# A change to a kernel

A Trainium2 kernel in raw Bass. Each change is traced through the code before it is run; then its result is given, and at the end why.

## The inputs

From the reference program:

~~~python
kernel_name = 'mk_gps_d2_gnn_r32_fb1e00'
~~~

The reference program's inputs, by name, type and shape:

~~~text
x: float32 [625, 512]
src: int32 [10000]
dst: int32 [10000]
L0_gnn_t0: float32 [1]
L0_gnn_mw1_0: float32 [512, 1024]
L0_gnn_mb1_0: float32 [1024]
L0_gnn_mlg_0: float32 [1024]
L0_gnn_mlb_0: float32 [1024]
L0_gnn_mw2_0: float32 [1024, 512]
L0_gnn_mb2_0: float32 [512]
L0_gnn_t1: float32 [1]
L0_gnn_mw1_1: float32 [512, 1024]
L0_gnn_mb1_1: float32 [1024]
L0_gnn_mlg_1: float32 [1024]
L0_gnn_mlb_1: float32 [1024]
L0_gnn_mw2_1: float32 [1024, 512]
L0_gnn_mb2_1: float32 [512]
L0_gnn_t2: float32 [1]
L0_gnn_mw1_2: float32 [512, 1024]
L0_gnn_mb1_2: float32 [1024]
L0_gnn_mlg_2: float32 [1024]
L0_gnn_mlb_2: float32 [1024]
L0_gnn_mw2_2: float32 [1024, 512]
L0_gnn_mb2_2: float32 [512]
L0_gnn_lng_1: float32 [512]
L0_gnn_lnb_1: float32 [512]
L0_gnn_lng_2: float32 [512]
L0_gnn_lnb_2: float32 [512]
L0_gnn_cw: float32 [1536, 512]
L0_gnn_cb: float32 [512]
L0_mix_qkv_w: float32 [512, 1536]
L0_mix_qkv_b: float32 [1536]
L0_mix_ln_g: float32 [512]
L0_mix_ln_b: float32 [512]
L0_mix_out_w: float32 [512, 512]
L0_mix_out_b: float32 [512]
L0_ffn_Wg: float32 [512, 8]
L0_ffn_W1: float32 [8, 512, 64]
L0_ffn_b1: float32 [8, 64]
L0_ffn_W2: float32 [8, 64, 512]
L0_ffn_b2: float32 [8, 512]
L1_gnn_W_e: float32 [8, 512, 64]
L1_gnn_W_r: float32 [8, 512, 64]
L1_gnn_a: float32 [8, 320]
L1_mix_W_qkv: float32 [1536, 512]
L1_mix_b_qkv: float32 [1536]
L1_mix_W_out: float32 [512, 512]
L1_mix_b_out: float32 [512]
L1_ffn_Wg: float32 [512, 8]
L1_ffn_bg: float32 [8]
L1_ffn_W1: float32 [8, 512, 64]
L1_ffn_b1: float32 [8, 64]
L1_ffn_W2: float32 [8, 64, 512]
L1_ffn_b2: float32 [8, 512]
L1_ffn_Ws1: float32 [512, 64]
L1_ffn_bs1: float32 [64]
L1_ffn_Ws2: float32 [64, 512]
L1_ffn_bs2: float32 [512]
~~~

## The kernel

This version passes the check below. Parts that the changes do not touch are left out, as marked.

~~~python
from contextlib import ExitStack
import concourse.bass as bass
from concourse import mybir
F32 = mybir.dt.float32
F16 = mybir.dt.float16
F32R = mybir.dt.float32r
I32 = mybir.dt.int32
U32 = mybir.dt.uint32
ALU = mybir.AluOpType
ACT = mybir.ActivationFunctionType
AX_X = mybir.AxisListType.X
RMAX = bass.bass_isa.ReduceOp.max
N, E, D = 625, 10000, 512
P = 125
NT = N // P
ET = E // P
KC = D // 128
HID = 2 * D
HC = HID // 128
H, HD = 8, 64
LAYERS = 3
ONE_HOTS = 8
TURNS = ET // 2
GATHERS = 4
SCORES = 8
HX = HD + 2
NP = 640
HEADROOM = 64.0
ARENA = 40500
HALF = 2 * ((N + 3) // 4)
PACK = 4096.0
CHUNKS = [(0, 3), (3, 6), (6, 10)]
# ... lines 33 to 38 stand in the diff
LN_EPS = 1e-5
PI = 3.141592653589793
WX = D + HD + H
WIDE = 96
WP = D + WIDE
HW = 4 * WIDE
ROWS = [("mb1_0", HID), ("mb1_1", HID), ("mb1_2", HID), ("mb2_0", D), ("mb2_1", D), ("mb2_2", D),
        ("lng_1", D), ("lnb_1", D), ("lng_2", D), ("lnb_2", D), ("qkv_b", 3 * D), ("out_b", D),
        ("cb", D), ("f0_b1", D), ("v_b", D), ("b_out", D), ("f1_b", WX), ("a_abs", D),
        ("a_src", D), ("a_dst", D), ("a_dif", D), ("t", LAYERS)]
COLS = [("mlg_0", HC), ("mlb_0", HC), ("mlg_1", HC), ("mlb_1", HC), ("mlg_2", HC), ("mlb_2", HC),
        ("ln_g", KC), ("ln_b", KC), ("q_b", KC), ("k_b", KC), ("a_prd", KC), ("a_difT", KC)]
def offsets(parts):
    at, out = 0, {}
    for name, n in parts:
        out[name] = (at, n)
        at += n
    return out, at
# ... lines 57 to 63 stand in the diff
KEYS_TURNED = (24, 25, 26, 27)
CONTEXT = 29
ATTENDED = (30, 31, 32, 33)
ROWS_TURNED = (32, 33, 34, 35, 36, 37, 38, 39)
PROJECTED = (34, 36, 38, TURNS, TURNS + 1)
SCORED = 6
TURNED = 3
def psum_jobs():
    jobs = [(("xnT", 0, i), "act") for i in range(NT)]
    jobs += [((name, i), "dve") for name in ("qk", "v") for i in range(NT)]
    for l in range(LAYERS):
        for j in range(KC):
            jobs += [(("den", l, j), "dve"), (("num", l, j), "dve")]
        if l == 0:
            jobs += [(("kv",), "dve")]
            jobs += lagged(lambda i: [(("qfT", i), "act")], lambda i: [(("mo", i), "dve")],
                           lambda i: [(("moT", i), "act")], lambda i: [(("mw", i), "dve")])
        jobs += lagged(lambda i: [(("u", l, i), "dve")], lambda i: [(("gT", l, i), "act")],
                       lambda i: [(("y", l, i), "dve")])
        jobs += [(("yT", l, i), "act") for i in range(NT)]
        jobs += lagged(lambda i: [(("cw", l, i), "dve")], lambda i: [],
                       lambda i: [(("xnT", 1, i), "act")] if l + 1 == LAYERS else [])
    jobs += [(("f0", i), "dve") for i in range(NT)]
    jobs += lagged(lambda i: [(("f0T", i), "act")], lambda i: [(("f0o", i), "dve")],
                   lambda i: [], lambda i: [(("xnT", 2, i), "act")])
    jobs += [(("hre", i), "dve") for i in range(NT)]
    for e in range(PROJECTED[-1] + 1):
        for turns, name, who in ((KEYS, "kT", "act"), (QUERIES, "qT", "act"),
                                 (VALUES, "v1", "dve"), (KEYS_TURNED, "kn", "act"),
                                 ((CONTEXT,), "ctx", "dve"), (ATTENDED, "oT", "act"),
                                 (ROWS_TURNED, "rT", "act"), (PROJECTED, "y1", "dve")):
            if e in turns:
                jobs += [((name, turns.index(e)) if name != "ctx" else (name,), who)]
    for g in range(NT * H + LAG):
        if g < NT * H:
            jobs += [(("pair", g // H, g % H), "dve")]
        if g >= LAG:
            i, h = divmod(g - LAG, H)
            jobs += [(("exT", i, h), "act")]
    jobs += [(("xnT", 3, i), "act") for i in range(NT)]
    jobs += [(("f1", i), "dve") for i in range(NT)]
    jobs += lagged(lambda i: [(("f1T", i), "act")], lambda i: [(("f1o", i), "dve")])
    return jobs
def lagged(*steps):
    out = []
    for i in range(NT + len(steps) - 1):
        for n, step in enumerate(steps):
            if 0 <= i - n < NT:
                out += step(i - n) or []
    return out
class PsumRing:
    SLOTS = 4
    def __init__(self, psum, filled, emptied):
        self.psum, self.filled_sem, self.emptied_sem = psum, filled, emptied
        self.place, self.nth, count = {}, [], {"act": 0, "dve": 0}
        self.at, self.before, last = [], [], {}
        for k, (name, who) in enumerate(psum_jobs()):
# ... lines 121 to 128 stand in the diff
    def slot(self, name):
        return self.psum[self.at[self.place[name]]]
    def claim(self, pe, name):
        before = self.before[self.place[name]]
        if before is not None:
            who, n = self.nth[before]
            pe.wait_ge(self.emptied_sem[who], n)
        return self.slot(name)
    def filled(self, last_matmul):
        last_matmul.then_inc(self.filled_sem, 1)
    def wait_filled(self, eng, name):
        eng.wait_ge(self.filled_sem, self.place[name] + 1)
        return self.slot(name)
    def emptied(self, last_read, name):
        last_read.then_inc(self.emptied_sem[self.nth[self.place[name]][0]], 1)
    def wait_emptied(self, eng, name):
        who, n = self.nth[self.place[name]]
        eng.wait_ge(self.emptied_sem[who], n)
class Steps:
    def __init__(self, eng, sem):
        self.eng, self.sem, self.n = eng, sem, 0
    def did(self, ins):
        ins.then_inc(self.sem, 1)
        self.n += 1
        return self.n
    def wait(self, n=None):
        self.eng.wait_ge(self.sem, self.n if n is None else n)
def build_gps(nc, a, out):
    with ExitStack() as ctx:
        with nc.sbuf_tensor("arena", [128, ARENA], F32) as arena:
            pass
        rounded = {}
        for at, end, name in ((0, 13824, None), (13824, 18944, "ex_low"), (18944, 29184, None),
                              (29184, 34304, "high_0"), (34304, 39424, "high_1"),
                              (39424, ARENA, None)):
            rounded[name] = ctx.enter_context(
# ... lines 165 to 168 left out
        def sig(name):
            if name not in signals:
                signals[name] = ctx.enter_context(nc.semaphore(name))
            return signals[name]
        ps = ctx.enter_context(nc.psum_tensor("ps", [128, 4096], F32))
        ring = PsumRing([ps[:, 1024 * s:1024 * (s + 1)] for s in range(4)], sig("psum_filled"),
                        {"act": sig("scalar_emptied"), "dve": sig("vector_emptied")})
# ... lines 176 to 233 left out
        high_0, high_1, low = (
# ... lines 235 to 237 left out
        ex_low, exm_low = low[:, 0], low[:, 1]
# ... lines 239 to 258 left out
        kv = view(11776, H * (HD + 1) + WIDE - HD - 1)
# ... lines 260 to 264 left out
        va = view(36864, NT * H * (HD + 1) + WIDE - HD - 1, parts=P)
# ... lines 266 to 279 left out
        hea = view(11144, NT * H * (HD + 1) + WIDE - HD - 1, parts=P)
        hrx = view(36800, NT * H * HX, parts=P).rearrange("p (i h e) -> p i h e", i=NT, h=H)
        hr_high, hr_low = low[:, 0], low[:, 1]
# ... lines 283 to 306 left out
        DT = N * H
# ... lines 308 to 313 left out
        otmp = view(13784, D, parts=P)
# ... lines 315 to 340 left out
        smax = small[0:P, 744:744 + 24].rearrange("p (k h) -> p k h", h=H)
        rden = small[0:P, 952:960]
# ... lines 343 to 346 left out
        def across_banks(n):
            return slice(512 - n // 2, 512 - n // 2 + n)
# ... lines 349 to 352 left out
        def _(sp):
# ... lines 354 to 371 left out
            for n in range(2):
                for i in range(NP // 128):
                    load(pairs_by_src[n][128 * i:128 * (i + 1), :]
                         .rearrange("p (k d) -> p k d", d=200),
                         fill[:, :].unsqueeze(1).to_broadcast([128, H * N // 200, 200]), "pairs_filled")
# ... lines 377 to 432 left out
            for i in range(NT):
                if i == 2:
                    ring.wait_emptied(sp, ("y1", NT - 1))
                if i >= 3:
                    ring.wait_emptied(sp, ("pair", i - 3, H - 1))
                rows = slice(P * i, P * i + 128)
                load(pt[i % 3], pairs_by_src[0][rows, :], f"pairs_loaded_{i % 3}")
                for b in range(2):
                    if i >= 1:
                        sp.wait_ge(sig("merged"), H * (i - 1) + 4 * (b + 1))
                    half = slice(DT // 2 * b, DT // 2 * (b + 1))
                    load(stage[:, half], pairs_by_src[1][rows, half], f"stage_loaded_{b}")
            sp.wait_ge(sig("merged"), NT * H)
# ... lines 446 to 455 left out
        def _(pool):
# ... lines 457 to 491 left out
            for i in range(NT):
                pool.wait_ge(sig("xn_ready"), i + 1)
                st.did(pool.tensor_scalar(exm[:, i, :], xn[:, i, :], 0.0, 1e-7, ALU.max, ALU.add))
# ... lines 495 to 506 left out
            for i in range(NT):
                pool.wait_ge(sig("square_sums"), i + 1)
                pool.tensor_tensor(rn[:, 2 * H * i:2 * H * (i + 1)],
                                   nrm2[:, 2 * H * i:2 * H * (i + 1)],
                                   minus_half[:, 0:1].to_broadcast([P, 2 * H]),
# ... lines 512 to 520 left out
                if l + 1 < LAYERS:
                    largest_exponent(l + 1)
                    leave_exm_low(l + 1)
            rsqrt_ln(2 * NT)
            pool.iota(edge_iota32, pattern=[[1, N]], base=0, channel_multiplier=0,
                      allow_small_or_imprecise_dtypes=True).then_inc(sig("edge_iota_ready"), 1)
            for i in range(NT):
                pool.wait_ge(sig("hr_high_ready"), i + 1)
                pool.tensor_tensor(hr_low[:, i, :].rearrange("p (h e) -> p h e", h=H),
                                   hrx[:, i, :, 0:HD],
                                   hr_high[:, i, :].bitcast(F32)
                                   .rearrange("p (h e) -> p h e", h=H),
                                   ALU.subtract).then_inc(sig("hr_low_ready"), 1)
            pool.wait_ge(sig("table_stored"), 32 * NT)
            pool.wait_ge(sig("pairs_filled"), 16 * 2 * (NP // 128))
            def gather(g):
                for rows, ends in ((gs, srci), (gd, dsti)):
                    pool.indirect_dma_start(
                        out=rows[:, g % GATHERS, :], out_offset=None, in_=table,
                        in_offset=bass.IndirectOffsetOnAxis(ap=ends[:, 2 * g:2 * g + 1], axis=0)
                    ).then_inc(sig(f"gathered_{g % GATHERS}"), 16)
            def scatter(g, n):
                t = 2 * g + n
                pool.wait_ge(sig("product_scored" if n else "gather_scored"), g + 1)
                if g:
                    pool.wait_ge(sig(f"scattered_{n}"), 16 * g)
                pool.indirect_dma_start(
                    out=pairs[n], out_offset=bass.IndirectOffsetOnAxis(
                        ap=pairi[:, t:t + 1], axis=0),
                    in_=sc[:, t % SCORES, :], in_offset=None
                ).then_inc(sig(f"scattered_{n}"), 16)
            pool.wait_ge(sig("tmp_free"), 1)
            pool.wait_ge(sig("spare_loaded"), 32)
            for g in range(GATHERS):
                gather(g)
            for g in range(TURNS):
                scatter(g, 0)
# ... lines 558 to 572 stand in the diff
            def turn(name, src_of, widths, at_of=None):
                slot = ring.claim(pe, name)
                for k, n in enumerate(widths):
                    at = at_of(k)
                    src = src_of(k)
                    rows = src.shape[0]
                    last = pe.transpose(slot[0:n, at:at + rows], src, ident[0:rows, 0:rows])
                ring.filled(last)
            def product(slot, m, lhsT_of, rhs_of, ks, n, extra=None):
                for lo in range(0, n, 512):
                    hi = min(lo + 512, n)
                    for k in range(ks):
                        last = mm(slot[0:m, lo:hi], lhsT_of(k), rhs_of(k)[:, lo:hi],
                                  start=(k == 0), stop=(k == ks - 1))
                return last
            def halves_product(slot, m, lhsT_of, rhs_of, ks, n):
                at, cut = across_banks(n).start, n // 2
                for lo, hi in ((0, cut), (cut, n)):
                    for k in range(ks):
                        last = mm(slot[0:m, at + lo:at + hi], lhsT_of(k), rhs_of(k)[:, lo:hi],
                                  start=(k == 0), stop=(k == ks - 1))
                return last
            def nodes(t, i):
                return lambda k: t[:, k, P * i:P * (i + 1)]
            pe.wait_ge(sig("zeros_ready"), 1)
            for n, (lo, hi) in enumerate(CHUNKS):
                if n:
                    pe.wait_ge(sig("raw_copied"), n)
                for i in range(NT):
                    mm(ps[0:P, 512 * i:512 * i + HALF], iota16z[:, 0:P], iota16z[:, 0:HALF],
                       start=True, stop=False, skip_group_check=True)
                with pe.Fori(lo, hi) as it:
                    for k in range(ONE_HOTS):
                        pe.wait_ge(sig("one_hots_ready"),
                                   it * (3 * ONE_HOTS // 2) + k + 1 + k // 2 + 1)
                        if k % 2:
                            pe.wait_ge(sig("scalar_hots_ready"),
                                       it * (ONE_HOTS // 2) + (k + 1) // 2)
                        for i in range(NT):
                            last = mm(ps[0:P, 512 * i:512 * i + HALF],
# ... lines 613 to 615 left out
                        last.then_inc(sig("one_hots_used"), 1)
# ... lines 617 to 632 left out
            def head_at(h):
                return 512 * (h // 4) + WIDE * (h % 4)
            def mix0():
# ... lines 636 to 638 left out
                for h in range(H):
                    at = head_at(h)
                    for i in range(NT):
                        v0 = (HD + 1) * (H * i + h)
                        last = mm(slot[:, at:at + WIDE], kf[:, i, 128 * h:128 * (h + 1)],
                                  va[:, v0:v0 + WIDE], start=(i == 0), stop=(i == NT - 1),
                                  skip_group_check=True)
                ring.filled(last)
# ... lines 647 to 650 left out
                def attend(i):
# ... lines 652 to 654 left out
                    for h in range(H):
                        at = head_at(h)
                        last = mm(slot[0:P, at:at + WIDE], qfT[:, i % 2, P * h:P * (h + 1)],
                                  kv[:, (HD + 1) * h:(HD + 1) * h + WIDE], start=True, stop=True,
                                  skip_group_check=True)
                    ring.filled(last)
# ... lines 661 to 670 left out
            for l in range(LAYERS):
# ... lines 672 to 675 left out
                for j in range(KC):
                    for n, (name, low) in enumerate((("den", ex_low), ("num", exm_low))):
                        slot = ring.claim(pe, (name, l, j))
                        for b in range(2):
                            for part in (high[l][:, n], low):
                                for i in range(NT):
                                    last = mm(slot[:, 512 * b:512 * b + HALF],
                                              part[:, i, 128 * j:128 * (j + 1)],
                                              counts[:, i, HALF * b:HALF * (b + 1)],
                                              start=(part is not low and i == 0),
                                              stop=(part is low and i == NT - 1))
                        ring.filled(last)
# ... lines 688 to 691 left out
                def widen(i):
                    slot = ring.claim(pe, ("u", l, i))
                    for k in range(KC):
                        if i == 0:
                            pe.wait_ge(sig("hT_ready"), KC * l + k + 1)
                        for lo in range(0, HID, 512):
                            last = mm(slot[0:P, lo:lo + 512], nodes(hT, i)(k),
                                      w1[:, k, lo:lo + 512], start=(k == 0), stop=(k == KC - 1))
                    ring.filled(last)
# ... lines 701 to 747 left out
            turned, product_at = ring.psum[2], ring.psum[3]
            def edge_turn(e):
# ... lines 750 to 752 left out
                for i in range(NT):
                    last = mm(turned[0:P, 128 * i:128 * i + P],
                              edge_hots[e % 2][:, 1, P * i:P * (i + 1)],
                              minus_ident, start=True, stop=True)
                last.then_inc(sig("edge_turned"), 1)
            def edge_product(e):
# ... lines 759 to 762 left out
                for part in (hr_high, hr_low):
                    for i in range(NT):
                        last = mm(product_at[0:P, at:at + D], hotsT[e % 2][:, i, :],
                                  part[:, i, :], start=(part is hr_high and i == 0),
                                  stop=(part is hr_low and i == NT - 1))
                last.then_inc(sig("edge_product"), 1)
# ... lines 769 to 779 left out
            def context():
# ... lines 781 to 783 left out
                for j in range(KC):
                    for i in range(NT):
                        last = mm(slot[:, 128 * j:128 * (j + 1)], kn[:, i, 128 * j:128 * (j + 1)],
                                  v1[:, i, 128 * j:128 * (j + 1)], start=(i == 0),
                                  stop=(i == NT - 1), skip_group_check=True)
                ring.filled(last)
# ... lines 790 to 829 left out
            sums = ring.psum[3]
            for g in range(NT * H + LAG + TURNED_LAG):
                i, h = divmod(g, H)
                if i < NT:
                    slot = ring.claim(pe, ("pair", i, h))
                    ring.filled(halves_product(slot, P, lambda k: lhsx[:, h, P * i:P * (i + 1)],
                                               lambda k: rhsx[:, h, :], 1, N))
                i, h = divmod(g - LAG, H)
                if 0 <= i < NT:
                    pe.wait_ge(sig("pair_weighted"), i * H + h + 1)
                    turn(("exT", i, h), lambda k: S[:, (g - LAG) % SCORED, P * k:P * (k + 1)], [P] * NT,
                         lambda k: 128 * k)
                i, h = divmod(g - LAG - TURNED_LAG, H)
                if 0 <= i < NT:
                    ring.wait_emptied(pe, ("exT", i, h))
                    if i and h % 4 == 0:
                        pe.wait_ge(sig("sums_used"), 2 * i - 1 + h // 4)
                    at = head_at(h)
                    for k in range(NT):
                        v0 = (HD + 1) * (H * k + h)
                        last = mm(sums[0:P, at:at + WIDE],
                                  exTh[:, (i * H + h) % TURNED, P * k:P * (k + 1)],
                                  hea[:, v0:v0 + WIDE], start=(k == 0), stop=(k == NT - 1),
                                  skip_group_check=True)
                    last.then_inc(sig("head_summed"), 1)
            pe.wait_ge(sig("sums_used"), 2 * NT)
# ... lines 856 to 876 left out
        def _(act):
            st = Steps(act, sig("scalar_step"))
            def copy(dst, src):
                return act.activation(dst, src, ACT.Copy)
# ... lines 881 to 887 left out
            def one_hots(it, k):
                static = isinstance(it, int) and it == 0
                t = slice(k, k + 1) if static else bass.ds(it * ONE_HOTS + k, 1)
# ... lines 891 to 895 left out
                act.activation(one_hot[:, k, 1, 0:HALF], far[:, k // 2, 0:HALF], ACT.Relu,
                               scale=neg_dstw[:, t], bias=dstw[:, t])\
# ... lines 898 to 910 left out
            def high_of_exm(l):
                for i in range(NT):
                    act.wait_ge(sig("exm_ready"), NT * l + i + 1)
                    act.activation(high[l][:, 1, i, :], exm[:, i, :], ACT.Copy)\
                       .then_inc(sig("exm_high"), 1)
            def copy_counts(n):
# ... lines 917 to 919 left out
                act.activation(raw, ps[0:P, 0:512 * NT].rearrange("p (i n) -> p i n", i=NT)
                               [:, :, 0:HALF], ACT.Copy).then_inc(sig("raw_copied"), 1)
# ... lines 922 to 944 left out
            def halves_tanh(s):
                for i in range(NT):
# ... lines 947 to 950 left out
                    act.activation(t, t, ACT.Tanh, scale=20.0).then_inc(sig("tanh_done"), 1)
            def angles(f, s, name):
                for i in range(NT):
# ... lines 954 to 958 left out
                    act.activation(o[:, :, 0, :], t, ACT.Sin, scale=PI / 4, bias=PI / 2)\
                       .then_inc(sig(name), 1)
                    act.activation(o[:, :, 1, :], t, ACT.Sin, scale=PI / 4)\
# ... lines 962 to 986 left out
            def mo_turned(i):
# ... lines 988 to 990 left out
                for k in range(KC):
                    last = act.activation(moT[:, i % 2, P * k:P * (k + 1)],
                                          slot[:, P * k:P * (k + 1)], ACT.Identity,
                                          scale=col("ln_g", k), bias=col("ln_b", k))
                ring.emptied(last, ("moT", i))
            act.wait_ge(sig("cols_loaded"), 32)
            lagged(q_turned, lambda i: None, mo_turned)
            for l in range(LAYERS):
                for i in range(NT):
                    slot = ring.wait_filled(act, ("gT", l, i))
                    for k in range(HC):
                        at = four_to_bank(k)
                        last = act.activation(gT[:, k, P * i:P * (i + 1)], slot[:, at:at + P],
                                              ACT.Relu, scale=col(f"mlg_{l}", k),
                                              bias=col(f"mlb_{l}", k))
                    ring.emptied(last, ("gT", l, i))
# ... lines 1007 to 1028 left out
            for i in range(NT):
                slot = ring.wait_filled(act, ("hre", i))
                act.activation(hrx[:, i, :, 0:HD],
                               slot[0:P, D:2 * D].rearrange("p (h e) -> p h e", h=H), ACT.Copy)\
                   .then_inc(sig("hr_copied"), 1)
                act.activation(hr_high[:, i, :], slot[0:P, D:2 * D], ACT.Copy)\
                   .then_inc(sig("hr_high_ready"), 1)
            def edge_turned(e):
# ... lines 1037 to 1039 left out
                act.activation(hotsT[e % 2], ring.psum[2][0:P, 0:128 * NT]
                               .rearrange("p (i n) -> p i n", i=NT)[:, :, 0:P], ACT.Copy)\
# ... lines 1042 to 1044 left out
                ring.emptied(act.activation(dst[:, j, :], slot[:, across_banks(N)], ACT.Identity,
                                            bias=col(bias, j)), (name, j))
            def k_exponential(j):
                act.wait_ge(sig("kmax_ready"), j + 1)
                act.activation(ek[:, j, :], ek[:, j, :], ACT.Exp, bias=kmax[:, j:j + 1],
                               accum_out=ksum[:, j:j + 1]).then_inc(sig("ek_ready"), 1)
            def k_natural(j):
                ring.wait_emptied(act, ("v1", NT - 1))
                slot = ring.wait_filled(act, ("kn", j))
                ring.emptied(copy(kn[:, :, 128 * j:128 * (j + 1)],
                                  slot[0:P, 0:NT * 128].rearrange("p (i c) -> p i c", i=NT)),
                             ("kn", j))
            def out_turned(j):
                slot = ring.wait_filled(act, ("oT", j))
                ring.emptied(copy(oT[:, j, :], slot[:, across_banks(N)]), ("oT", j))
            def rows_turned(h):
                if h == 0:
                    act.wait_ge(sig("rhsx_terms"), 1)
                slot = ring.wait_filled(act, ("rT", h))
                rows = slot[0:HX, 0:128 * NT].rearrange("p (i n) -> p i n", i=NT)[:, :, 0:P]
                act.activation(rhsx[:, h, :].rearrange("p (i n) -> p i n", i=NT), rows,
                               ACT.Identity, scale=not_last, bias=ident[0:HX, HX - 1:HX])
                ring.emptied(act.activation(lhsx[:, h, :].rearrange("p (i n) -> p i n", i=NT),
                                            rows, ACT.Identity, scale=prdx_of(0, h),
                                            bias=prdx_of(1, h)), ("rT", h))
            for e in range(TURNS + 1):
                if e < TURNS:
                    edge_turned(e)
                if e - 1 in KEYS:
                    kq_turned("kT", ek, "k_b", KEYS.index(e - 1))
                if e - 1 in QUERIES:
                    kq_turned("qT", qT, "q_b", QUERIES.index(e - 1))
                if e - 3 in KEYS:
                    k_exponential(KEYS.index(e - 3))
                if e - 1 in KEYS_TURNED:
                    k_natural(KEYS_TURNED.index(e - 1))
                if e - 1 in ATTENDED:
# ... lines 1082 to 1089 stand in the diff
                        act.wait_ge(sig("head_summed"), g - LAG - TURNED + 1)
                    ring.emptied(copy(exTh[:, (g - LAG) % TURNED, :].rearrange("p (k n) -> p k n", k=NT),
                                      slot[0:P, 0:NT * 128].rearrange("p (k n) -> p k n", k=NT)
                                      [:, :, 0:P]), ("exT", i, h))
# ... lines 1094 to 1102 stand in the diff
                    if i == (0, 1)[n]:
                        act.wait_ge(sig("f1_gap"), n + 1)
                        act.activation(p12[:, 0, lo:hi], p12[:, 1, lo:hi], ACT.Exp)\
                            .then_inc(sig("f1_exp"), 1)
                if i >= 2:
                    ring.wait_filled(act, ("f1o", i - 2))
                slot = ring.wait_filled(act, ("f1T", i))
                copy(g1T[:, i % 2, 0:KC * P], slot[:, 0:KC * P])
                ring.emptied(copy(g1T[0:HD + H + 1, i % 2, 512:512 + P],
                                  slot[0:HD + H + 1, 512:512 + P]), ("f1T", i))
        @block.vector
        def _(v):
            st = Steps(v, sig("vector_step"))
            TT, TS, STT = v.tensor_tensor, v.tensor_scalar, v.scalar_tensor_tensor
            lns, lns_done = [0], [0]
            def ln_stats(parts):
                i = lns[0] % NT
                lns[0] += 1
                for n, part in enumerate(parts):
                    st.did(v.bn_stats(stat[:, 12 * i + 6 * n:12 * i + 6 * (n + 1)], part))
                st.wait()
                st.did(v.bn_aggr(mv[:, i, :], stat[:, 12 * i:12 * i + 6 * len(parts)]))
                st.wait()
                TS(mv[:, i, 1:2], mv[:, i, 1:2], LN_EPS, None, ALU.add)\
                    .then_inc(sig("variance_ready"), 1)
            def ln_apply(dst, src):
                i = lns_done[0] % NT
                lns_done[0] += 1
                v.wait_ge(sig("rstd_ready"), lns_done[0])
                return TS(dst, src, mv[:, i, 0:1], rstd[:, i:i + 1], ALU.subtract, ALU.mult)
            def stats_of_x(i):
                ln_stats([x[:, i, :]])
            def normed_x(i):
                ln_apply(xn[:, i, :], x[:, i, :]).then_inc(sig("xn_ready"), 1)
            st.did(v.memset(iota16z[:, :], 0.0))
            st.wait()
            v.memset(zmax, -3e38).then_inc(sig("zeros_ready"), 1)
# ... lines 1140 to 1145 left out
            st.did(STT(out=pairf, in0=srcf, scalar=float(N), in1=dstf, op0=ALU.mult, op1=ALU.add))
# ... lines 1147 to 1151 left out
            st.did(STT(out=dstm, in0=above, scalar=-float(HALF), in1=dstf, op0=ALU.mult,
                       op1=ALU.add))
            st.did(TS(dstw, above, PACK - 1, 1.0, ALU.mult, ALU.add))
# ... lines 1155 to 1163 left out
            for k in range(ONE_HOTS):
                one_hots(k, slice(k, k + 1))
# ... lines 1166 to 1170 left out
            def messages(l, i):
                st.did(TS(exm[:, i, :], (xl if l else xn)[:, i, :], 0.0, 1e-7, ALU.max, ALU.add))
# ... lines 1173 to 1176 left out
            def largest_exponent(l):
# ... lines 1178 to 1180 left out
                TS(zneg, zall, -1.0, HEADROOM, ALU.mult, ALU.add).then_inc(sig("zneg_ready"), 1)
            def weigh(l, i):
                v.wait_ge(sig("ex_ready"), NT * l + i + 1)
                TT(exm[:, i, :], exm[:, i, :], ex[:, i, :], ALU.mult).then_inc(sig("exm_ready"), 1)
                v.wait_ge(sig("exm_ready"), NT * l + i + 1)
                TT(ex_low[:, i, :], ex[:, i, :], high[l][:, 0, i, :].bitcast(F32),
                   ALU.subtract).then_inc(sig("ex_low_ready"), 1)
            lower, higher = counts[:, :, 0:HALF], counts[:, :, HALF:]
            def unpack(n):
                v.wait_ge(sig("raw_copied"), n + 1)
                st.did(TS(upper, raw, 1 / PACK, (1 - PACK / 2) / PACK, ALU.mult, ALU.add))
                st.wait()
                st.did(TS(upper, upper, 1.5 * 2 ** 23, -1.5 * 2 ** 23, ALU.add, ALU.add))
                st.wait()
                st.did(STT(out=raw, in0=upper, scalar=-PACK, in1=raw, op0=ALU.mult, op1=ALU.add))
# ... lines 1196 to 1201 left out
                st.did(TT(higher, higher.bitcast(F32), upper, ALU.add))
                st.wait()
                last = TT(lower, lower.bitcast(F32), raw, ALU.add)
                last.then_inc(sig("unpacked" if n + 1 < len(CHUNKS) else "counts_ready"), 1)
            v.wait_ge(sig("x_loaded"), 32)
            for i in range(3):
                stats_of_x(i)
            one_hot_turns(1, 2)
            for i in range(3, NT):
                stats_of_x(i)
# ... lines 1212 to 1234 left out
            def squares(i):
                v.wait_ge(sig("squares"), i + 1)
                v.tensor_reduce(nrm2[:, 16 * i:16 * (i + 1)],
                                th[:, i, :].rearrange("p (g e) -> p g e", e=HD),
                                AX_X, ALU.add).then_inc(sig("square_sums"), 1)
            for i in range(NT):
                slot = ring.wait_filled(v, ("qk", i))
                ring.emptied(TT(qk[:, i, :], slot[0:P, :], qkvr[:, 0:2 * D], ALU.add), ("qk", i))
# ... lines 1243 to 1245 left out
            def values0(*tiles):
                for i in tiles:
                    slot = ring.wait_filled(v, ("v", i))
                    ring.emptied(TT(va4[:, i, :, 0:HD],
                                    slot[0:P, 0:D].rearrange("p (h e) -> p h e", h=H),
                                    qkvr[:, 2 * D:].rearrange("p (h e) -> p h e", h=H), ALU.add),
                                 ("v", i))
            def scaled(s, name):
                for i in range(NT):
                    TT(th[:, i, D * s:D * (s + 1)].rearrange("p (g e) -> p g e", e=HD),
                       qk[:, i, D * s:D * (s + 1)].rearrange("p (g e) -> p g e", e=HD),
                       rn[:, 16 * i + H * s:16 * i + H * (s + 1)].unsqueeze(2)
                       .to_broadcast([P, H, HD]), ALU.mult).then_inc(sig(name), 1)
# ... lines 1259 to 1261 left out
            TT(tn, nrm2, rn, ALU.mult).then_inc(sig("norms_ready"), 1)
# ... lines 1263 to 1266 left out
            def aggregate(l, j):
# ... lines 1268 to 1272 left out
                if KC * l + j >= 2:
                    ring.wait_emptied(v, ("num", *divmod(KC * l + j - 2, KC)))
                st.did(TS(r2, halves(slot), 1e-37, None, ALU.max))
                st.wait()
                ring.emptied(v.reciprocal(r, r), ("den", l, j))
                ring.wait_emptied(v, ("den", l, j))
                slot = ring.wait_filled(v, ("num", l, j))
                ring.emptied(TT(r2, r2, halves(slot), ALU.mult), ("num", l, j))
                ring.wait_emptied(v, ("num", l, j))
                TT(xT[:, j, :], xT[:, j, :], r[:, 0:N], ALU.add).then_inc(sig("hT_ready"), 1)
# ... lines 1283 to 1285 left out
            st.did(TS(pw, pw, 1.5, 0.75, ALU.mult, ALU.add))
            def feature(f, m, i):
                o = f[:, i, :].rearrange("p (h c e) -> p h c e", h=H, c=2)
                b = m[:, i, :].rearrange("p (h e) -> p h e", h=H).unsqueeze(2)\
                    .to_broadcast([P, H, 2, HD])
                return TT(o, o, b, ALU.mult)
# ... lines 1292 to 1301 left out
            for i in range(NT):
                v.wait_ge(sig("q_logs"), i + 1)
                TT(q2[:, i, :].rearrange("p (h e) -> p h e", h=H),
                   q2[:, i, :].rearrange("p (h e) -> p h e", h=H),
                   pw[:, i, :].unsqueeze(2).to_broadcast([P, H, HD]),
# ... lines 1307 to 1311 left out
            def divide_heads(dst, slot, eps):
                s = heads(slot)
                r = rden[:, 0:H].rearrange("p (b h) -> p b h", b=2)
                st.did(TS(r, s[:, :, :, HD], eps, None, ALU.add))
                st.wait()
                st.did(v.reciprocal(r, r))
                st.wait()
                return TT(dst.rearrange("p (b h e) -> p b h e", b=2, h=4), s[:, :, :, 0:HD],
                          r.unsqueeze(3).to_broadcast([P, 2, 4, HD]), ALU.mult)
# ... lines 1321 to 1328 left out
            def add_to_x(name, i):
                slot = ring.wait_filled(v, name)
                ring.emptied(TT(x[:, i, :], x[:, i, :], slot[0:P, 0:D], ALU.add), name)
            lagged(attended, lambda i: None, lambda i: add_to_x(("mw", i), i))
            for l in range(LAYERS):
# ... lines 1334 to 1340 left out
                for i in range(NT + 2):
                    j = i - 2
                    if i < NT:
# ... lines 1344 to 1346 left out
                        ring.emptied(TT(u[:, i % 2, :], slot[0:P, :], b1r, ALU.add), ("u", l, i))
                        ring.wait_emptied(v, ("u", l, i))
                        ln_stats([u[:, i % 2, 0:D], u[:, i % 2, D:HID]])
                    if j >= 0:
# ... lines 1351 to 1354 left out
                        ring.emptied(TT(y, slot[0:P, 0:D], b2r, ALU.add), ("y", l, j))
# ... lines 1356 to 1360 left out
                    if j >= 0:
                        if l:
                            st.did(ln_apply(y, y))
                            st.wait()
                            st.did(TT(y, y, lngr, ALU.mult))
                            st.wait()
                            st.did(TT(y, y, lnbr, ALU.add))
                            st.wait()
                            STT(out=xl[:, j, :], in0=y, scalar=0.0, in1=xl[:, j, :],
                                op0=ALU.max, op1=ALU.add).then_inc(sig("xl_ready"), 1)
# ... lines 1371 to 1375 left out
                if l == 0:
                    v.wait_ge(sig("bias_loaded"), 32)
                    ring.wait_emptied(v, ("mw", NT - 1))
                    for n in range(2):
                        st.did(TT(x[:, :, :], x[:, :, :],
                                  biasr[:, D * n:D * (n + 1)].unsqueeze(1).to_broadcast([P, NT, D]),
                                  ALU.add))
                        st.wait()
                for i in range(NT + 1):
# ... lines 1385 to 1388 left out
                    if l + 1 == LAYERS:
                        if i >= 1:
                            ring.wait_emptied(v, ("cw", l, i - 1))
                            stats_of_x(i - 1)
# ... lines 1393 to 1404 left out
            def two_weights(gap, exp, n):
                t = slice(*GATES[n])
                st.wait()
                TT(p12[:, 1, t], top8[:, t, 1], top8[:, t, 0], ALU.subtract)\
                    .then_inc(sig(gap), 1)
                v.wait_ge(sig(exp), n + 1)
                st.did(TS(p12[:, 2, t], p12[:, 0, t], 1.0, None, ALU.add))
                st.wait()
                st.did(v.reciprocal(p12[:, 2, t], p12[:, 2, t]))
                st.wait()
                st.did(TT(p12[:, 0, t], p12[:, 0, t], p12[:, 2, t], ALU.mult))
                st.wait()
            def fg_in(i):
                ring.wait_emptied(v, ("f0", i))
                for n, t in ((2, fg1), (0, fg2)):
                    STT(out=t[:, i, :], in0=fh[:, i, :], scalar=p12[:, n, i:i + 1],
                        in1=f0b1r, op0=ALU.mult, op1=ALU.add).then_inc(sig("f0_in"), 1)
            def fg_sum(i):
                v.wait_ge(sig("f0_gelu"), 2 * (i + 1))
                TT(fg1[:, i, :], fg1[:, i, :], fg2[:, i, :], ALU.add).then_inc(sig("fg_ready"), 1)
# ... lines 1425 to 1438 left out
            for i in range(NT):
                add_to_x(("f0o", i), i)
                ring.wait_emptied(v, ("f0o", i))
                stats_of_x(i)
# ... lines 1443 to 1450 left out
            st.did(TT(ar[:, 3, :], ar[:, 3, :], ar[:, 0, :], ALU.subtract))
# ... lines 1452 to 1454 left out
            for i in range(NT):
# ... lines 1456 to 1462 left out
                for n, t in ((2, he_i), (1, he_i), (3, hr_i)):
                    st.did(TT(tmp[:, n - 1, :].rearrange("p (h e) -> p h e", h=H), t,
                              ar[:, n, :].rearrange("p (h e) -> p h e", h=H), ALU.mult))
                st.wait()
                st.did(v.tensor_reduce(hrx[:, i, :, HD],
                                       tmp[:, 1, :].rearrange("p (h e) -> p h e", h=H),
                                       AX_X, ALU.add))
                st.did(TT(tmp[:, 0, :], tmp[:, 0, :], tmp[:, 2, :], ALU.subtract))
                st.wait()
                v.tensor_reduce(hrx[:, i, :, HD + 1],
                                tmp[:, 0, :].rearrange("p (h e) -> p h e", h=H),
                                AX_X, ALU.add).then_inc(sig("hrx_ready"), 1)
                v.wait_ge(sig("hrx_ready"), i + 1)
            v.wait_ge(sig("prdx_loaded"), 16 * 2 * 3)
            st.did(TT(prdx[0:HD, 1, :], prdx[0:HD, 1, :], prdx[0:HD, 2, :], ALU.subtract))
            for n in range(2):
                st.did(v.tensor_copy(prdx[HD:HX, n, :],
                                     ident[HD:HX, HX - 1 - n:HX - n].to_broadcast([2, H])))
            TS(not_last, ident[0:HX, HX - 1:HX], -1.0, 1.0, ALU.mult, ALU.add)\
# ... lines 1482 to 1494 left out
            def values(i):
                slot = ring.wait_filled(v, ("v1", i))
                ring.emptied(TT(v1[:, i, :], slot[0:P, 0:D], v1r, ALU.add), ("v1", i))
            def context():
                st.did(v.memset(ctxb, 0.0))
                v.wait_ge(sig("ek_ready"), KC)
                st.did(v.reciprocal(krec, ksum))
                st.wait()
                slot = ring.wait_filled(v, ("ctx",))
                for j in range(KC):
                    for g in range(2):
                        r = slice(HD * g, HD * (g + 1))
                        last = TS(ctxb[r, j, HD * g:HD * (g + 1)],
                                  slot[r, 128 * j + HD * g:128 * j + HD * (g + 1)],
                                  krec[r, j:j + 1], None, ALU.mult)
                ring.emptied(last, ("ctx",))
            def mix1_out(i):
                v.wait_ge(sig("wo1_loaded"), 32)
                slot = ring.wait_filled(v, ("y1", i))
                st.did(TT(x[:, i, :], x[:, i, :], b1or, ALU.add))
                st.wait()
                ring.emptied(TT(x[:, i, :], x[:, i, :], slot[0:P, 0:D], ALU.add), ("y1", i))
            def one_hots_of_edges(e):
                if e >= 2:
                    v.wait_ge(sig("edge_turned"), e - 1)
                t = slice(2 * e + 1, 2 * e + 2)
# ... lines 1521 to 1523 left out
                STT(out=edge_hots[e % 2][:, 1, :], in0=edge_iota, scalar=edge_srcf[:, t],
                    in1=edge_hots[e % 2][:, 0, :], op0=ALU.is_equal, op1=ALU.subtract)\
                    .then_inc(sig("edge_hots_ready"), 1)
            def weighted_rise(dst, src, name):
                STT(out=dst, in0=src, scalar=0.0, in1=ar[:, 0, :], op0=ALU.max,
                    op1=ALU.mult).then_inc(sig(name), 1)
            def score(src, g, n):
# ... lines 1531 to 1533 left out
                v.tensor_reduce(sc[0:P, t % SCORES, :], src.rearrange("p (h e) -> p h e", h=H),
                                AX_X, ALU.add)\
# ... lines 1536 to 1538 left out
            for g in range(TURNS):
# ... lines 1540 to 1545 left out
                weighted_rise(dif, ring.psum[3][0:P, 512 * (g % 2):512 * (g % 2) + D],
                              "product_weighted")
                v.wait_ge(sig(f"gathered_{k}"), 32 * (g // GATHERS + 1))
                TT(gd[0:P, k, :], gd[0:P, k, :], gs[0:P, k, :], ALU.subtract)\
# ... lines 1550 to 1554 left out
                v.wait_ge(sig("gather_weighted"), g + 1)
                score(gd[0:P, k, :], g, 0)
                if g - 2 in KEYS:
                    k_largest(KEYS.index(g - 2))
                if g - 1 in VALUES:
                    values(VALUES.index(g - 1))
                if g - 1 == CONTEXT:
                    context()
                if g - 1 in PROJECTED:
                    mix1_out(PROJECTED.index(g - 1))
            def prdx_of(n, h):
                at = KC * (h % 2) + h // 2
                return prdx[0:HX, n, at:at + 1]
            for i, turn in enumerate(PROJECTED):
                if turn >= TURNS - 1:
                    mix1_out(i)
            def merge(i, k):
                if k == 0:
                    v.wait_ge(sig(f"pairs_loaded_{i % 3}"), 16 * (i // 3 + 1))
                if k % 4 == 0:
                    v.wait_ge(sig(f"stage_loaded_{k // 4}"), 16 * (i + 1))
                part = slice(N * k, N * (k + 1))
                TT(pt[i % 3][0:P, part], pt[i % 3][0:P, part], stage[0:P, part],
                   ALU.max).then_inc(sig("merged"), 1)
            for k in range(H):
                merge(0, k)
            for g in range(NT * H + LAG + SUM_LAG + NORM_LAG):
                i, h = divmod(g, H)
                if i < NT:
                    if h == 0:
                        v.wait_ge(sig("merged"), H * (i + 1))
                    p3 = pt[i % 3][0:P, :].rearrange("p (d h) -> p d h", h=H)
                    Sg = S[:, g % SCORED, :]
                    if g >= SCORED:
                        ring.wait_filled(v, ("exT", *divmod(g - SCORED, H)))
                    slot = ring.wait_filled(v, ("pair", i, h))
                    ring.emptied(v.tensor_tensor_reduce(
# ... lines 1592 to 1600 stand in the diff
                        merge(i + 1, h)
                j, h = divmod(g - LAG - SUM_LAG, H)
                if 0 <= j < NT and h % 4 == 3:
                    b = h // 4
# ... lines 1605 to 1624 stand in the diff
            v.wait_ge(sig("f1_loaded"), 64)
            def f1_in(i):
                slot = ring.wait_filled(v, ("f1", i))
                at = across_banks(WP).start
                ring.emptied(TT(g1[:, i, 0:WX], slot[0:P, at:at + WX], f1r, ALU.add), ("f1", i))
                ring.wait_emptied(v, ("f1", i))
                st.did(v.tensor_copy(lg8[:, i, :], g1[:, i, WX - H:WX]))
                st.wait()
                st.did(v.max(top8[:, i, :], lg8[:, i, :]))
                st.wait()
                st.did(v.max_index(idx8[:, i, :], top8[:, i, :], lg8[:, i, :]))
                st.wait()
                st.did(v.tensor_copy(idf8[:, i, :], idx8[:, i, :]))
            def g1_of(i):
                comb = g1[:, i, WX - H:WX]
                st.did(TS(comb, io8, idf8[:, i, 1:2], p12[:, 0, i:i + 1], ALU.is_equal, ALU.mult))
                st.did(TS(lg8[:, i, :], io8, idf8[:, i, 0:1], p12[:, 2, i:i + 1],
                          ALU.is_equal, ALU.mult))
                st.wait()
                st.did(TT(comb, comb, lg8[:, i, :], ALU.add))
                st.did(TS(g1[:, i, D:D + HD], g1[:, i, D:D + HD], 0.0, 0.5, ALU.max, ALU.mult))
                st.did(v.memset(g1[:, i, WX:WX + 1], 0.5))
                st.wait()
                h3 = g1[:, i, 0:D].rearrange("p (h e) -> p h e", h=H)
                STT(out=h3, in0=h3, scalar=0.0, in1=comb.unsqueeze(2).to_broadcast([P, H, HD]),
                    op0=ALU.max, op1=ALU.mult).then_inc(sig("g1_ready"), 1)
            for i in range(NT - 1):
                f1_in(i)
            two_weights("f1_gap", "f1_exp", 0)
            g1_of(0)
            g1_of(1)
            f1_in(NT - 1)
            two_weights("f1_gap", "f1_exp", 1)
            for i in range(2, NT):
                g1_of(i)
            for i in range(NT):
# ... lines 1661 to 1709 left out
~~~

## The check

Each version is built for the chip and then run in the instruction-level simulator with its race detector on. The run must end, and the outputs must be finite and agree with the reference within bounds. A version can fail by a data race, a semaphore race, a deadlock, NaN or inf, wrong values, a read of memory that it has not written, or a refusal by the build. The simulator fills memory that was never written with NaN and refuses most reads of bytes that still belong to an earlier tile.

## Change 1, to the kernel above

~~~diff
--- before.py
+++ after.py
@@ -33,6 +33,7 @@
 GATES = [(0, NT - 1), (NT - 1, NT)]
 TURNED_LAG = 1
 SUM_LAG = 2
+STATS_LAG = 1
 NORM_LAG = 3
 LAG = 4
 NO_EDGE = -1e30
@@ -57,7 +58,6 @@
 ROW_AT, ROW_LEN = offsets(ROWS)
 COL_AT, COL_LEN = offsets(COLS)
 BESIDE_EDGES = ("kT", "qT", "v1", "kn", "ctx", "oT", "y1", "rT")
-BESIDE_SUMS = ("pair", "exT")
 KEYS = (1, 3, 5, 7)
 QUERIES = (9, 11, 13, 15)
 VALUES = (16, 18, 19, 21, 23)
@@ -121,8 +121,12 @@
             count[who] += 1
             self.place[name] = k
             self.nth.append((who, count[who]))
-            at = k % (2 if name[0] in BESIDE_EDGES else 3 if name[0] in BESIDE_SUMS else
-                      self.SLOTS)
+            if name[0] == "pair":
+                at = name[2] % 2
+            elif name[0] == "exT":
+                at = 2
+            else:
+                at = k % (2 if name[0] in BESIDE_EDGES else self.SLOTS)
             self.at.append(at)
             self.before.append(last.get(at))
             last[at] = k
@@ -558,15 +562,37 @@
                 if g + GATHERS < TURNS:
                     gather(g + GATHERS)
                 scatter(g, 1)
-            for g in range(NT * H + LAG + SUM_LAG):
+            def least_bias(g):
+                i, h = divmod(g, H)
+                ring.wait_emptied(pool, ("pair", i, h))
+                low = smax[:, 0, h:h + 1]
+                pool.tensor_scalar(smax[:, 1, h:h + 1], low, 0.2, low, ALU.mult, ALU.min)\
+                    .then_inc(sig("least_ready"), 1)
+            for g in range(2):
+                least_bias(g)
+            for g in range(NT * H + LAG + SUM_LAG + STATS_LAG):
                 i, h = divmod(g, H)
                 if i < NT:
                     pool.wait_ge(sig("pair_exp"), g + 1)
+                    if (g + 1) // H + 1 < NT:
+                        pool.wait_ge(sig("merged"), H + g + 2)
+                    elif g + 1 < NT * H:
+                        pool.wait_ge(sig("bias_ready"), g + 2)
                     Sg = S[:, g % SCORED, :]
                     pool.tensor_tensor(Sg, Sg, counts[:, i, 0:N].bitcast(F32),
                                        ALU.mult).then_inc(sig("pair_weighted"), 1)
-                if g >= LAG + SUM_LAG and (g - LAG - SUM_LAG) % H == H - 1:
+                if g + 2 < NT * H:
+                    least_bias(g + 2)
+                j, left = divmod(g - LAG - SUM_LAG - STATS_LAG, H)
+                if 0 <= j < NT and left == H - 1:
                     rsqrt_ln()
+                j, h = divmod(g - LAG - SUM_LAG, H)
+                if 0 <= j < NT and h % 4 == 3:
+                    b = h // 4
+                    pool.wait_ge(sig("sums_used"), 2 * j + b + 1)
+                    half = slice(256 * b, 256 * (b + 1))
+                    pool.tensor_tensor(x[:, j, half], x[:, j, half], otmp[:, half], ALU.add)\
+                        .then_inc(sig("heads_added"), 1)
         @block.tensor
         def _(pe):
             mm = pe.matmul
@@ -1082,8 +1108,8 @@
                     out_turned(ATTENDED.index(e - 1))
                 if e - 1 in ROWS_TURNED:
                     rows_turned(ROWS_TURNED.index(e - 1))
-            for g in range(NT * H + LAG):
-                if g >= LAG:
+            for g in range(NT * H + LAG + SUM_LAG):
+                if LAG <= g < NT * H + LAG:
                     i, h = divmod(g - LAG, H)
                     slot = ring.wait_filled(act, ("exT", i, h))
                     if g - LAG >= TURNED:
@@ -1094,9 +1120,22 @@
                 i, h = divmod(g, H)
                 if i < NT:
                     act.wait_ge(sig("bias_ready"), g + 1)
+                    act.wait_ge(sig("least_ready"), g + 1)
                     Sg = S[:, g % SCORED, :]
                     act.activation(Sg, Sg, ACT.Exp, scale=-1.0,
                                    bias=smax[:, 1, h:h + 1]).then_inc(sig("pair_exp"), 1)
+                j, h = divmod(g - LAG - SUM_LAG, H)
+                if 0 <= j < NT and h % 4 == 3:
+                    b = h // 4
+                    act.wait_ge(sig("sums_inverted"), 2 * j + b + 1)
+                    if j:
+                        act.wait_ge(sig("heads_added"), 2 * (j - 1) + b + 1)
+                    for n in range(4):
+                        at = 512 * b + WIDE * n
+                        last = act.activation(otmp[:, HD * (4 * b + n):HD * (4 * b + n + 1)],
+                                              ring.psum[3][0:P, at:at + HD], ACT.Copy,
+                                              scale=rden[:, 4 * b + n:4 * b + n + 1])
+                    last.then_inc(sig("sums_used"), 1)
             xn_turned(3)
             for i in range(NT):
                 for n, (lo, hi) in enumerate(GATES):
@@ -1592,9 +1631,6 @@
                         Sg, slot[0:P, across_banks(N)], p3[:, :, h], -1.0, 3e38, ALU.add,
                         ALU.min, smax[:, 0, h:h + 1]), ("pair", i, h))
                     ring.wait_emptied(v, ("pair", i, h))
-                    low = smax[:, 0, h:h + 1]
-                    STT(out=smax[:, 1, h:h + 1], in0=low, scalar=0.2, in1=low, op0=ALU.mult,
-                        op1=ALU.min)
                     STT(out=Sg, in0=Sg, scalar=0.2, in1=Sg, op0=ALU.mult, op1=ALU.min)\
                         .then_inc(sig("bias_ready"), 1)
                     if i + 1 < NT:
@@ -1605,20 +1641,16 @@
                     v.wait_ge(sig("head_summed"), j * H + h + 1)
                     s4 = ring.psum[3][0:P, 512 * b:512 * b + HW]\
                         .rearrange("p (h e) -> p h e", h=4)
-                    o, r = otmp[:, 256 * b:256 * (b + 1)], rden[:, 4 * b:4 * (b + 1)]
+                    r = rden[:, 4 * b:4 * (b + 1)]
+                    if j:
+                        v.wait_ge(sig("sums_used"), 2 * (j - 1) + b + 1)
                     st.did(TS(r, s4[:, :, HD], 1e-16, None, ALU.add))
                     st.wait()
-                    st.did(v.reciprocal(r, r))
-                    st.wait()
-                    TT(o.rearrange("p (h e) -> p h e", h=4), s4[:, :, 0:HD],
-                       r.unsqueeze(2).to_broadcast([P, 4, HD]), ALU.mult)\
-                        .then_inc(sig("sums_used"), 1)
-                    v.wait_ge(sig("sums_used"), 2 * j + b + 1)
-                    st.did(TT(x[:, j, 256 * b:256 * (b + 1)], x[:, j, 256 * b:256 * (b + 1)], o,
-                              ALU.add))
-                    if b:
-                        st.wait()
-                        stats_of_x(j)
+                    v.reciprocal(r, r).then_inc(sig("sums_inverted"), 1)
+                j, left = divmod(g - LAG - SUM_LAG - STATS_LAG, H)
+                if 0 <= j < NT and left == H - 1:
+                    v.wait_ge(sig("heads_added"), 2 * (j + 1))
+                    stats_of_x(j)
                 j, left = divmod(g - LAG - SUM_LAG - NORM_LAG, H)
                 if 0 <= j < NT and left == H - 1:
                     normed_x(j)
~~~

### Trace

1. The diff, hunk by hunk.
   - `STATS_LAG = 1` is new; `BESIDE_SUMS` goes.
   - `PsumRing`: "pair" uses slot `name[2] % 2`, "exT" uses slot 2. Slot 3 stays with `sums`.
   - Pool: `least_bias(g)` reads `smax[:, 0, h]`, writes `smax[:, 1, h]` and increments `least_ready`. There are new waits on `merged` and `bias_ready`, `rsqrt_ln` moves one trip later, and the addition of `otmp` into `x` moves here with `heads_added`.
   - Scalar: the loop grows to 46 trips, waits on `least_ready` before Exp, and scales the sums from PSUM slot 3 into `otmp`, incrementing `sums_used`.
   - Vector: the bias STT goes, the division becomes a reciprocal with `sums_inverted`, and `stats_of_x(j)` waits for `heads_added`, one trip later.

2. PSUM slots. H is 8, so `h % 2` equals `g % 2`. Pair 0 takes banks 0-1, pair 1 banks 2-3, pair 2 banks 0-1 again. exT always takes banks 4-5 and the sums banks 6-7. `self.before.append(last.get(at))` makes pair 2 wait for pair 0 and exT g wait for exT g-1. The first pair in a slot waits for the last earlier user of that slot in the job list. Is a slot refilled before it is read? `claim` waits on that predecessor's exact count for its recorded reading engine, and each pair or exT has only one reading engine, so no.

3. The smax cells. `least_bias(g)` starts with `ring.wait_emptied(pool, ("pair", i, h))`, and that increment sits on the `tensor_tensor_reduce` that writes `smax[:, 0, h]`. The read is ordered. The Exp of g waits `least_ready >= g + 1` and `bias_ready >= g + 1`. Could the next value for the same h overwrite too soon? `least_bias(g+2)` follows `pair_exp >= g + 1` and replaces the bias of g-6, already used. Vector's write at g+8 follows exT g+2 filled, hence `pair_weighted` g+3, hence Exp g+2 and `least_ready` g+3. It is closed. The operands are SBUF `[P, 1]` values and an immediate, so nothing here touches PSUM from GpSimd, which the Trainium skill's PSUM page forbids.

4. `sums_used`. Its only increment among the new lines is on Scalar, 2j+b+1 after each half. Vector waits `2 * (j - 1) + b + 1` before rewriting `rden`, and PE waits `2 * i - 1 + h // 4` before rewriting the bank. For j=0, b=0: Vector at g=9 waits `head_summed >= 4`, then increments `sums_inverted` to 1. Scalar at g=9 waits for it, reads bank 6 and increments `sums_used` to 1. PE writes bank 6 again for head index 8 after `sums_used >= 1`. Vector and Scalar reads of that bank are chained by `sums_inverted`. Meanwhile PE may be in bank 7, which is a different bank. No collision appears.

5. `otmp` and `x`. Pool waits `sums_used >= 2j+b+1` before reading the half of `otmp`. Scalar waits `heads_added >= 2(j-1)+b+1` before replacing it. The addition into `x` precedes `stats_of_x(j)` through `heads_added >= 2(j+1)`. The data order is sound, provided that the queues advance.

6. The merge waits on Pool. At trip g, Pool waits `merged >= H + g + 2`. Eight merges come from `merge(0, k)`, and Vector trip g adds number 8+g+1, so the wait needs Vector trip g+1 as far as its merge. For g=0 that is 10, reached in Vector trip 1. Does Vector trip g+1 need Pool trip g before its merge? It needs pair g+1, and exT g-5 filled, so `pair_weighted` g-4. PE trip g, which precedes pair g+1, needs `pair_weighted` g-3 for exT g-4. Neither needs Pool trip g. At g=31, `(g + 1) // H + 1` is 5, so the `bias_ready` wait takes over with value 33, again Vector trip g+1. This wait closes by itself.

7. Now the order inside one Pool trip: the weighting TT, then `if g + 2 < NT * H: least_bias(g + 2)`, then `rsqrt_ln`, then the `heads_added` block. `least_bias(g+2)` blocks Pool until Vector has done the `tensor_tensor_reduce` of trip g+2. Does Vector ever need the tail of Pool trip g before reaching trip g+2?
   - Trips 0, 1: `least_bias(0)` and `(1)` precede the loop; trip 0 asks for pair 2. Vector trips 0 and 1 have no sums or stats, so Vector reaches pair 2.
   - Trip 9: `divmod(9-6, 8)` is (0, 3), so the tail gives `heads_added` = 1. Before it, `least_bias(11)` needs Vector trip 11. Vector trips 9 and 10 contain no `heads_added` wait: trip 9 only waits `head_summed >= 4`. It passes.
   - Trip 13: `divmod(13-6, 8)` is (0, 7), so the tail gives `heads_added` = 2. Before it, `least_bias(15)` waits for pair (1, 7) emptied, done in Vector trip 15.

8. Vector around there. In trip 14, `divmod(g - LAG - SUM_LAG - STATS_LAG, H)` is divmod(7, 8) = (0, 7). The branch runs `v.wait_ge(sig("heads_added"), 2 * (j + 1))`, which is 2. Trip 15's reduce comes after this in Vector's stream. Only Pool trip 13's tail brings the value from 1 to 2.

9. Can either wait be met otherwise? `wait_emptied` for pair 15 asks `vector_emptied` for that job's own ordinal; each Vector-read job contributes one increment, and after pair 14 the count is one short. The remaining jobs in this phase are exT, which count on `scalar_emptied`. The only increment of `heads_added` is the Pool TT, behind `least_bias` in the same stream. PE and Scalar cannot supply either. Thus Pool trip 13 waits for Vector trip 15, while Vector trip 14 waits for Pool trip 13. Timing cannot change this, because both are program-order positions.

10. Progress up to that point. PE may produce pair 15 and Scalar may reach Exp 14, but both then stall: Exp 15 needs `least_ready >= 16`. The `rsqrt_ln` for j=0 sits in Pool trip 14, so it is not reached. The same pattern would recur for j = 1, 2 and 3, at Pool trips 21, 29 and 37 where g+2 is below 40.

11. Weighing. The slot changes, smax reuse, bank 6 and 7 sharing and `otmp` reuse all show ordering waits. The cycle between `least_bias(15)` and `heads_added >= 2` is certain on every schedule and is met in the first node tile. The forecast is a deadlock.

Verdict before the run: it deadlocks (chance of passing: 3 in 100).

### Result

The version deadlocked.

~~~text
DeadlockException: Deadlock detected!
simulate(): machine quiescent with 18 timeline(s) still parked — deadlock:
  Core 0: PL waits for DVE, DVE waits for PL.
  The program has branches, so an instruction said to be still to come may never run.
  Core 0: PL is stuck at I-1132 (TensorScalarPtr, kernel.py:569): vector_emptied (Sem102) is 131 and must be >= 132. DVE I-9319 (ISA, kernel.py:1630) would add 1, but comes 5 instructions after I-8857, where DVE is stuck; 34 more instructions would add to it.
  Core 0: DVE is stuck at I-8857 (BNStats, kernel.py:1161): heads_added (Sem168) is 1 and must be >= 2. PL I-1134 (TensorTensor, kernel.py:594) would add 1, but comes 1 instruction after I-1132, where PL is stuck; 8 mo
~~~

## Trying a fix

Steps 7 to 9 found this: PL's wait for `vector_emptied` 132 (at 131) is `least_bias(15)`, and DVE's wait for `heads_added` 2 (at 1) is `stats_of_x(0)`; the message's end is cut. Pool must add the heads before asking for pair g+2, so `least_bias` moves last.

~~~diff
--- before.py
+++ after.py
@@ -582,6 +582,4 @@
                     pool.tensor_tensor(Sg, Sg, counts[:, i, 0:N].bitcast(F32),
                                        ALU.mult).then_inc(sig("pair_weighted"), 1)
-                if g + 2 < NT * H:
-                    least_bias(g + 2)
                 j, left = divmod(g - LAG - SUM_LAG - STATS_LAG, H)
                 if 0 <= j < NT and left == H - 1:
@@ -594,4 +592,6 @@
                     pool.tensor_tensor(x[:, j, half], x[:, j, half], otmp[:, half], ALU.add)\
                         .then_inc(sig("heads_added"), 1)
+                if g + 2 < NT * H:
+                    least_bias(g + 2)
         @block.tensor
         def _(pe):
~~~

Pool trip 13 now needs only Scalar and Vector trip 13 for `heads_added` 2, plus the merge of Vector trip 14, which precedes the statistics. `rsqrt_ln` in trip 14 needs Vector trip 14. Exp 13 uses `least_bias(13)` from Pool trip 11, so no new cycle shows. `smax` reuse stays ordered by `pair_exp` and `least_ready`. The remaining risk is a race that the deadlock hid, in aliased storage or left-out lines. Chance of passing: 85 in 100.

The patched version passed the check.

The pass confirms that the cycle is gone at node tiles j = 0 to 3; tile 4 had none, because its heads are added in Pool trips 41 and 45, where g+2 is past the last pair; the patched version was not run on a chip. The patch cures the fault and keeps the whole change. It gives up the bias of pair g+2 being formed ahead of that trip's `rsqrt_ln` or addition. By program order, moving the call only on trips that add heads would also do; that was not run. The forecast's need of `rsqrt_ln` for Vector trip 14 rests on left-out lines, so it is only likely.

## Why change 1 failed

An in-order queue must not place an increment behind a wait that only a later point of the other queue can meet, when that queue needs the increment first. The code's program order decides this. Before the change Vector formed the bias and added the heads itself, so its own stream ordered both.

A chip would hang too (not run). The Trainium skill's page on debugging hangs lists unsatisfiable semaphore waits as a cause.

The trace in hindsight. The forecast was right. Steps 7 to 9 decided it, and the message names the same two waits; its 34 later increments are pairs 16 to 39, which are 24, with five `f1` and five `f1o` jobs.

The failing run does not test step 10's recurrence at Pool trips 21, 29 and 37, since it stopped at the first cycle. The pass of the patched version agrees with steps 2 to 6 on the slots, `smax`, the sums' banks, `otmp` and the merge waits. Step 10 places the `rsqrt_ln` for j=0 in Pool trip 14, which the lag constants confirm. Step 10 stops PE one pair too early: pair 14 is emptied before Vector's stuck wait, so PE can also produce pair 16, and it stalls at the claim for pair 17, which waits for pair 15 to be emptied. This does not touch the cycle. No second fault showed.

To carry over. When work moves to another in-order queue with look-ahead, list for each trip the other engine's trip that every wait needs. Check that no increment needed at an earlier point there stands behind a wait that only a later point can meet, especially on trips where occasional tail work runs.
